# A change to a kernel

A Trainium2 kernel in Tile. Each change is traced through the code before it is run; then its result is given, and at the end why.

## The inputs

From the reference program:

~~~python
kernel_name = 'mk_seq_preln_d1_jaxref_r8_923712'
_drawn_inputs = setup_inputs
def setup_inputs(seed: int=0):
    np.random.seed(seed)
    _w = jnp.asarray
    def _L0_attn_setup():
        import jax, jax.numpy as jnp
        import numpy as np
        D_MODEL = 128
        D_STATE = 16
        D_CONV = 4
        EXPAND = 2
        D_INNER = EXPAND * D_MODEL
        DT_RANK = (D_MODEL + 15) // 16
        BATCH = 2
        SEQLEN = 256
        key = jax.random.key(seed)
        ks = jax.random.split(key, 8)
        s = lambda k, shape, scale: jax.random.normal(k, shape, dtype=jnp.float32) * scale
        return {'x': s(ks[0], (BATCH, SEQLEN, D_MODEL), 1.0), 'W_in': s(ks[1], (D_MODEL, 2 * D_INNER), D_MODEL ** (-0.5)), 'conv_w': s(ks[2], (D_INNER, 1, D_CONV), 0.3), 'conv_b': jnp.zeros((D_INNER,), dtype=jnp.float32), 'W_x': s(ks[3], (D_INNER, DT_RANK + 2 * D_STATE), D_INNER ** (-0.5)), 'W_dt': s(ks[4], (DT_RANK, D_INNER), 2.0 * DT_RANK ** (-0.5)), 'b_dt': s(ks[5], (D_INNER,), 0.1), 'A_log': jnp.log(jnp.tile(jnp.arange(1, D_STATE + 1, dtype=jnp.float32), (D_INNER, 1))), 'D': jnp.ones((D_INNER,), dtype=jnp.float32), 'W_out': s(ks[6], (D_INNER, D_MODEL), D_INNER ** (-0.5))}
    _L0_attn_in = _L0_attn_setup()
    def _L0_ffn_setup():
        import jax, jax.numpy as jnp
        import numpy as np
        B, T, C = (4, 256, 128)
        E, FF, TOPK = (8, 256, 2)
        key = jax.random.key(seed)
        k1, k2, k3, k4 = jax.random.split(key, 4)
        s_in = 1.0 / np.sqrt(C)
        s_ff = 1.0 / np.sqrt(FF)
        return {'x': jax.random.normal(k1, (B, T, C), dtype=jnp.float32), 'gate_w': jax.random.normal(k2, (E, C), dtype=jnp.float32) * s_in, 'w1': jax.random.normal(k3, (E, FF, C), dtype=jnp.float32) * s_in, 'w2': jax.random.normal(k4, (E, C, FF), dtype=jnp.float32) * s_ff}
    _L0_ffn_in = _L0_ffn_setup()
    _d = {'L0_attn_x': _L0_attn_in['x'], 'L0_attn_W_in': _L0_attn_in['W_in'], 'L0_attn_conv_w': _L0_attn_in['conv_w'], 'L0_attn_conv_b': _L0_attn_in['conv_b'], 'L0_attn_W_x': _L0_attn_in['W_x'], 'L0_attn_W_dt': _L0_attn_in['W_dt'], 'L0_attn_b_dt': _L0_attn_in['b_dt'], 'L0_attn_A_log': _L0_attn_in['A_log'], 'L0_attn_D': _L0_attn_in['D'], 'L0_attn_W_out': _L0_attn_in['W_out'], 'L0_ffn_gate_w': _L0_ffn_in['gate_w'], 'L0_ffn_w1': _L0_ffn_in['w1'], 'L0_ffn_w2': _L0_ffn_in['w2']}
    _x0 = _d['L0_attn_x']
    _d['L0_attn_x'] = jax.random.normal(jax.random.fold_in(jax.random.key(seed), 1), (32, 256, 128), dtype=_x0.dtype)
    del _x0
    return _d
def setup_inputs(seed=0):
    import zlib
    import numpy as np
    out = dict(_drawn_inputs(seed))
    spreads = {'L0_attn_conv_b': (0.0, 0.1), 'L0_attn_D': (1.0, 0.2)}
    factors = {'L0_attn_b_dt': 3.332}
    for name, (base, spread) in spreads.items():
        noise = np.random.default_rng([zlib.crc32(name.encode()), seed]).standard_normal(out[name].shape)
        drawn = base * np.exp(spread * noise) if base else spread * noise
        out[name] = jnp.asarray(drawn.astype(out[name].dtype))
    for name, factor in factors.items():
        out[name] = (out[name] * factor).astype(out[name].dtype)
    return out
~~~

## The kernel

This version passes the check below. Lines that stand in the diff are not repeated here, as marked.

~~~python
from contextlib import ExitStack
import concourse.bass as bass
import concourse.tile as tile
from concourse import mybir
# ... lines 5 to 10 stand in the diff
P = 128
BPT = 2
L = 256
TOK = BPT * L
Q = TOK // P
DI = 256
DC = DI // P
NS = 16
NP = NS // 2
RK = 8
KC = 4
PADL = 4
E = 8
FF = 256
# ... lines 25 to 38 stand in the diff
    tc: tile.TileContext,
    x: bass.AP,
    w_in: bass.AP,
    conv_w: bass.AP,
    conv_b: bass.AP,
    w_x: bass.AP,
    w_dt: bass.AP,
    b_dt: bass.AP,
    a_log: bass.AP,
    d_skip: bass.AP,
    w_out: bass.AP,
    gate_t: bass.AP,
    w1_t: bass.AP,
    w2_t: bass.AP,
    out: bass.AP,
):
    nc = tc.nc
    NT = x.shape[0] // TOK
    PSUM = bass.MemoryType.PSUM
    DRAM = bass.MemoryType.DRAM
    cp = ctx.enter_context(tc.tile_pool(name="const", bufs=1))
    pw = ctx.enter_context(tc.tile_pool(name="pw", bufs=2))
    ps_y = ctx.enter_context(tc.tile_pool(name="ps_y", bufs=1, space=PSUM))
    ps_u = ctx.enter_context(tc.tile_pool(name="ps_u", bufs=1, space=PSUM))
    ps_d = ctx.enter_context(tc.tile_pool(name="ps_d", bufs=1, space=PSUM))
    ps_w = ctx.enter_context(tc.tile_pool(name="ps_w", bufs=4, space=PSUM))
# ... lines 65 to 284 stand in the diff
            y = d["y"] = ps_y.tile([P, Q, P], F32, tag="y", name=f"y_{i}_{c}")
# ... lines 286 to 302 stand in the diff
                    start=False,
# ... lines 304 to 322 stand in the diff
                    po[:, q, :],
                    d["yt", c][:, q * P : (q + 1) * P],
                    wo_sb[:, c, :],
# ... lines 326 to 383 stand in the diff
                    pe[:, q, :],
                    hs[:, f, q * P : (q + 1) * P],
                    w2_sb[:, e, f, :],
# ... lines 387 to 394 stand in the diff
                )
            nc.gpsimd.tensor_tensor(x2, x2, sc, ALU.add)
        else:
            for q in range(Q):
# ... lines 399 to 479 stand in the diff
    L0_attn_conv_w,
    L0_attn_conv_b,
    L0_attn_W_x,
    L0_attn_W_dt,
    L0_attn_b_dt,
    L0_attn_A_log,
    L0_attn_D,
    L0_attn_W_out,
    L0_ffn_gate_w,
    L0_ffn_w1,
    L0_ffn_w2,
):
    import numpy as np
    import concourse.bacc as bacc
    from concourse.bass_utils import run_bass_kernel_spmd
    def per_channel(a):
        a = np.asarray(a)
        return np.moveaxis(a.reshape((DC, P) + a.shape[1:]), 0, 1)
    arrays = {
        "x": np.asarray(L0_attn_x).reshape(-1, P),
        "w_in": np.asarray(L0_attn_W_in),
        "conv_w": np.asarray(L0_attn_conv_w).reshape(DI, KC).T,
        "conv_b": per_channel(L0_attn_conv_b),
        "w_x": np.asarray(L0_attn_W_x),
        "w_dt": np.asarray(L0_attn_W_dt),
        "b_dt": np.asarray(L0_attn_b_dt).reshape(1, DI),
        "a_log": per_channel(L0_attn_A_log),
        "d_skip": per_channel(L0_attn_D),
        "w_out": np.asarray(L0_attn_W_out),
        "gate_t": np.asarray(L0_ffn_gate_w).T,
        "w1_t": np.transpose(np.asarray(L0_ffn_w1), (2, 0, 1)),
        "w2_t": np.transpose(np.asarray(L0_ffn_w2).reshape(E, P, FC, P), (3, 0, 2, 1)),
    }
    arrays = {f"in_{k}": np.ascontiguousarray(v) for k, v in arrays.items()}
    nc = bacc.Bacc("TRN2", target_bir_lowering=False, num_devices=1)
    args = [
        nc.dram_tensor(k, v.shape, mybir.dt.from_np(v.dtype), kind="ExternalInput").ap()
        for k, v in arrays.items()
    ]
    o = nc.dram_tensor("out", arrays["in_x"].shape, F32, kind="ExternalOutput").ap()
    with tile.TileContext(nc) as tc:
        mamba_moe_kernel(tc, *args, o)
    r = run_bass_kernel_spmd(nc, [arrays], core_ids=[0])
    return r.results[0]["out"].reshape(np.shape(L0_attn_x))
~~~

## The check

Each version is built for the chip and then run in the instruction-level simulator with its race detector on. The run must end, and the outputs must be finite and agree with the reference within bounds. A version can fail by a data race, a semaphore race, a deadlock, NaN or inf, wrong values, a read of memory that it has not written, or a refusal by the build. The simulator fills memory that was never written with NaN and refuses most reads of bytes that still belong to an earlier tile. Tile gives a tile its slot at its first write; tiles of one tag take their slots in the order in which the code first writes them, while other ready work may be reordered; a deadlock over slots is found when the kernel is built.

## Change 1, to the kernel above

~~~diff
--- before.py
+++ after.py
@@ -5,6 +5,7 @@
 from concourse.masks import make_identity
 from concourse._compat import with_exitstack
 F32 = mybir.dt.float32
+F32R = mybir.dt.float32r
 AF = mybir.ActivationFunctionType
 ALU = mybir.AluOpType
 AX = mybir.AxisListType
@@ -25,14 +26,23 @@
 FC = FF // P
 EPS = 1e-5
 STEPS = DC * NP
-BIG = 3.0e38
+DT0 = 2 * NS
+ONE = DT0 + RK
+HR = 64
+EXP_SET = "natural_log_exp_and_others"
 NDA = 9
 NB = 4
-NC_ = 5
-SILU_AT = 4
-EXP_AT = 10
-MOE_ACT = (1, 4, 6)
-NSMALL = 1.0e-38
+NC_ = 4
+NH = 3
+NHS = 8
+ON_ACT = (0, 1, 2, 7)
+T_YSUM, T_INPUT, T_SCAN = 0.0, 0.1, 0.55
+DECAYS_AT = {
+    0: -2.0, 1: -1.8, 2: -1.0, 3: -0.8, 4: 0.0, 5: 0.2, 6: 1.0, 7: 1.2, 8: 2.3,
+    9: 3.0, 10: 3.2, 11: 4.6, 12: 4.8, 13: 12.0, 14: 13.0, 15: 13.2,
+}
+IN_AT = (21.5, 22.5, 23.5, 24.3, 24.7, 25.3, 25.7, 26.5)
+OUT_AT = (26.7, 27.6, 28.6, 29.6, 30.6, 31.6, 32.6, 33.6)
 @with_exitstack
 def mamba_moe_kernel(
     ctx: ExitStack,
@@ -65,220 +75,273 @@
     dram = ctx.enter_context(tc.tile_pool(name="dram", bufs=2, space=DRAM))
     xq = x.rearrange("(n q p) d -> n p q d", q=Q, p=P)
     oq = out.rearrange("(n q p) d -> n p q d", q=Q, p=P)
-    def load_x(i, name):
-        t = pw.tile([P, Q, P], F32, tag="x", name=f"x_{name}{i}", bufs=3)
-        nc.sync.dma_start(out=t, in_=xq[i])
-        return t
-    x_first = load_x(0, "a")
+    ident = cp.tile([P, P], F32, name="ident")
     w_in_sb = cp.tile([P, 2 * DI], F32, name="w_in_sb")
-    nc.sync.dma_start(out=w_in_sb, in_=w_in)
-    wc_sb = cp.tile([P, KC, DI], F32, name="wc_sb")
-    nc.sync.dma_start(out=wc_sb, in_=conv_w.unsqueeze(0).to_broadcast([P, KC, DI]))
-    DT0 = 2 * NS
-    NR = DT0 + RK + 1
-    wx_sb = cp.tile([P, DC, NR], F32, name="wx_sb")
-    nc.gpsimd.memset(wx_sb[:, :, NR - 1 :], 0.0)
-    wx_v = w_x.rearrange("(c p) n -> p c n", p=P)
-    nc.sync.dma_start(out=wx_sb[:, :, :DT0], in_=wx_v[:, :, RK:])
-    nc.sync.dma_start(out=wx_sb[:, :, DT0 : DT0 + RK], in_=wx_v[:, :, :RK])
+    cb_sb = cp.tile([P, DC], F32, name="cb_sb")
+    wx_sb = cp.tile([P, DC, HR], F32, name="wx_sb")
+    one_sb = cp.tile([P, 1], F32, name="one_sb")
     wdt_sb = cp.tile([P, DI], F32, name="wdt_sb")
-    nc.sync.dma_start(out=wdt_sb[DT0 : DT0 + RK, :], in_=w_dt)
-    nc.sync.dma_start(out=wdt_sb[DT0 + RK : NR, :], in_=b_dt)
-    cb_sb = cp.tile([P, DC], F32, name="cb_sb")
-    nc.scalar.dma_start(out=cb_sb, in_=conv_b)
-    dsk_sb = cp.tile([P, DC], F32, name="dsk_sb")
-    nc.scalar.dma_start(out=dsk_sb, in_=d_skip)
-    al_sb = cp.tile([P, DC, NS], F32, name="al_sb")
-    nc.scalar.dma_start(out=al_sb, in_=a_log)
+    a_sb = cp.tile([P, DC, NS], F32, name="a_sb")
+    dd_sb = cp.tile([P, DC, P], F32, name="dd_sb")
+    mhalf = cp.tile([P, Q], F32, name="mhalf")
+    before = cp.tile([P, E, E], F32, name="before")
     wo_sb = cp.tile([P, DC, P], F32, name="wo_sb")
-    nc.sync.dma_start(out=wo_sb, in_=w_out.rearrange("(c p) m -> p c m", p=P))
-    gt_sb = cp.tile([P, E], F32, name="gt_sb")
-    nc.sync.dma_start(out=gt_sb, in_=gate_t)
-    w1_sb = cp.tile([P, E, FF], F32, name="w1_sb")
-    nc.sync.dma_start(out=w1_sb, in_=w1_t)
     w2_sb = cp.tile([P, E, FC, P], F32, name="w2_sb")
-    nc.sync.dma_start(out=w2_sb, in_=w2_t)
-    ident = cp.tile([P, P], F32, name="ident")
-    make_identity(nc, ident)
-    mhalf = cp.tile([P, Q], F32, name="mhalf")
-    nc.gpsimd.memset(mhalf, -0.5)
-    before = cp.tile([P, E, E], F32, name="before")
-    nc.gpsimd.memset(before, 1.0)
-    nc.gpsimd.affine_select(
-        out=before,
-        in_=before,
-        compare_op=ALU.is_gt,
-        fill=0.0,
-        base=0,
-        pattern=[[1, E], [-1, E]],
-        channel_multiplier=0,
-    )
-    a_sb = cp.tile([P, DC, NS], F32, name="a_sb")
-    nc.scalar.activation(a_sb, al_sb, AF.Exp)
-    nc.vector.tensor_scalar_mul(a_sb, a_sb, -1.0)
-    nc.vector.tensor_mul(
-        wc_sb, wc_sb, w_in_sb[:, :DI].unsqueeze(1).to_broadcast([P, KC, DI])
-    )
-    dd_sb = cp.tile([P, DC, P], F32, name="dd_sb")
-    for c in range(DC):
-        nc.vector.tensor_scalar_mul(dd_sb[:, c, :], ident, dsk_sb[:, c : c + 1])
-    da_bufs = []
-    for k in range(NDA):
-        t = cp.tile([P, 2, BPT, L], F32, name=f"da_{k}", tag=f"da_{k}")
-        nc.gpsimd.memset(t[:, :, :, 0:1], 0.0)
-        da_bufs.append(t)
-    xt_bufs = []
-    for k in range(2):
-        t = cp.tile([P, BPT, PADL + L], F32, name=f"xt_{k}", tag=f"xt_{k}")
-        nc.gpsimd.memset(t[:, :, :PADL], 0.0)
-        xt_bufs.append(t)
+    wc_r = [cp.tile([P, KC, DI], F32R, name=f"wc_r{k}") for k in range(2)]
+    wr_r = [cp.tile([P, DI], F32R, name=f"wr_r{k}") for k in range(2)]
+    w1_r = [cp.tile([P, E, FF], F32R, name=f"w1_r{k}") for k in range(2)]
+    gt_r = [cp.tile([P, E], F32R, name=f"gt_r{k}") for k in range(2)]
+    xt1_r = [cp.tile([P, BPT, PADL + L], F32R, name=f"xt1_r{k}") for k in range(2)]
+    da_bufs = [cp.tile([P, 2, BPT, L], F32, name=f"da_{k}") for k in range(NDA)]
+    PARTS = ((0, 1), (1, 0), (0, 0))
+    def split(parts, src, eng=None):
+        (eng or nc.vector).tensor_copy(parts[0], src)
+        nc.vector.tensor_tensor(parts[1], src, parts[0].bitcast(F32), ALU.subtract)
     def flat(t):
         return t.rearrange("p a b -> p (a b)")
     def psw(name):
         return ps_w.tile([P, TOK], F32, tag="w", name=name)
-    def layernorm(src, name, eng):
-        st = pw.tile([P, Q, 6], F32, tag="st", name=f"st_{name}")
-        mv = pw.tile([P, Q, 2], F32, tag="mv", name=f"mv_{name}")
+    def big(name):
+        return pw.tile([P, DC, TOK], F32, tag="hs", name=name, bufs=NHS)
+    st = {}
+    todo = []
+    def at(time, piece):
+        todo.append((time, len(todo), piece))
+    def load_x(i, what):
+        t = pw.tile([P, Q, P], F32, tag="x", name=f"x{what}_{i}", bufs=2)
+        nc.sync.dma_start(out=t, in_=xq[i])
+        return t
+    def setup_first():
+        st[0] = {"x": load_x(0, "a")}
+        nc.sync.dma_start(out=w_in_sb, in_=w_in)
+        cwb = big("cwb").rearrange("p c (k d) -> p (c k) d", d=DI)
+        nc.scalar.dma_start(out=cwb, in_=conv_w.unsqueeze(0).to_broadcast([P, KC, DI]))
+        nc.scalar.dma_start(out=cb_sb, in_=conv_b)
+        nc.gpsimd.memset(wx_sb, 0.0)
+        wx_v = w_x.rearrange("(c p) n -> p c n", p=P)
+        nc.sync.dma_start(out=wx_sb[:, :, :DT0], in_=wx_v[:, :, RK:])
+        nc.sync.dma_start(out=wx_sb[:, :, DT0 : DT0 + RK], in_=wx_v[:, :, :RK])
+        for r in (DT0, HR + DT0):
+            nc.sync.dma_start(out=wdt_sb[r : r + RK, :], in_=w_dt)
+            nc.sync.dma_start(out=wdt_sb[r + RK : r + RK + 1, :], in_=b_dt)
+        al = pw.tile([P, DC, NS], F32, tag="sm0", name="al", bufs=1)
+        nc.scalar.dma_start(out=al, in_=a_log)
+        dsk = pw.tile([P, DC], F32, tag="sm1", name="dsk", bufs=1)
+        nc.scalar.dma_start(out=dsk, in_=d_skip)
+        nc.gpsimd.memset(mhalf, -0.5)
+        make_identity(nc, ident)
+        for t in xt1_r:
+            nc.gpsimd.memset(t.bitcast(F32)[:, :, :PADL], 0.0)
+        for t in da_bufs:
+            nc.gpsimd.memset(t[:, :, :, 0:1], 0.0)
+        nc.vector.tensor_mul(
+            cwb, cwb, w_in_sb[:, :DI].unsqueeze(1).to_broadcast([P, KC, DI])
+        )
+        split(wc_r, cwb)
+        split(wr_r, w_in_sb[:, DI:])
+        nc.vector.tensor_add(one_sb, ident[:, ONE : ONE + 1], ident[:, HR + ONE : HR + ONE + 1])
+        nc.scalar.preload_act_table_set(EXP_SET)
+        nc.scalar.activation(a_sb, al, AF.Exp)
+        nc.vector.tensor_scalar_mul(a_sb, a_sb, -1.0)
+        for c in range(DC):
+            nc.vector.tensor_scalar_mul(dd_sb[:, c, :], ident, dsk[:, c : c + 1])
+    def setup_rest():
+        nc.sync.dma_start(out=wo_sb, in_=w_out.rearrange("(c p) m -> p c m", p=P))
+        gt = pw.tile([P, E], F32, tag="sm0", name="gt", bufs=1)
+        nc.sync.dma_start(out=gt, in_=gate_t)
+        split(gt_r, gt)
+        for hf in range(2):
+            w1h = big(f"w1h{hf}").rearrange("p c (e f) -> p (c e) f", f=FF)
+            es = slice(hf * E // 2, (hf + 1) * E // 2)
+            nc.sync.dma_start(out=w1h, in_=w1_t[:, es, :])
+            split([t[:, es, :] for t in w1_r], w1h)
+        nc.sync.dma_start(out=w2_sb, in_=w2_t)
+        nc.gpsimd.memset(before, 1.0)
+        nc.gpsimd.affine_select(
+            out=before,
+            in_=before,
+            compare_op=ALU.is_gt,
+            fill=0.0,
+            base=0,
+            pattern=[[1, E], [-1, E]],
+            channel_multiplier=0,
+        )
+    def ln_stats(i, src, what):
+        d = st[i]
+        sta = pw.tile([P, Q, 6], F32, tag="st", name=f"st_{what}{i}")
+        mv = d["mv"] = pw.tile([P, Q, 2], F32, tag="mv", name=f"mv_{what}{i}")
         for q in range(Q):
-            nc.vector.bn_stats(st[:, q, :], src[:, q, :])
+            nc.vector.bn_stats(sta[:, q, :], src[:, q, :])
         for q in range(Q):
-            nc.vector.bn_aggr(mv[:, q, :], st[:, q, :])
-        rs = pw.tile([P, Q], F32, tag="rs", name=f"rs_{name}")
-        ve = pw.tile([P, Q], F32, tag="ve", name=f"ve_{name}")
+            nc.vector.bn_aggr(mv[:, q, :], sta[:, q, :])
+        ve = pw.tile([P, Q], F32, tag="ve", name=f"ve_{what}{i}")
         nc.vector.tensor_scalar_add(ve, mv[:, :, 1], EPS)
+        rs = d["rs"] = pw.tile([P, Q], F32, tag="rs", name=f"rs_{what}{i}")
         nc.gpsimd.tensor_tensor(rs, ve, mhalf, ALU.pow)
-        xn = pw.tile([P, Q, P], F32, tag="xn", name=f"xn_{name}", bufs=1)
+    def ln_apply(i, src, what):
+        d = st[i]
+        mr = pw.tile([P, Q], F32, tag="mr", name=f"mr_{what}{i}")
+        nc.vector.scalar_tensor_tensor(mr, d["mv"][:, :, 0], -1.0, d["rs"], ALU.mult, ALU.mult)
+        xn = d["xn"] = pw.tile([P, Q, P], F32, tag="xn", name=f"xn_{what}{i}", bufs=1)
         for q in range(Q):
-            eng.tensor_scalar(
-                xn[:, q, :], src[:, q, :], mv[:, q, 0:1], rs[:, q : q + 1], ALU.subtract, ALU.mult
+            nc.scalar.activation(
+                xn[:, q, :],
+                src[:, q, :],
+                AF.Identity,
+                bias=mr[:, q : q + 1],
+                scale=d["rs"][:, q : q + 1],
             )
-        return xn
     def transposes(dst, src):
         for q in range(Q):
             nc.tensor.transpose(dst[:, q * P : (q + 1) * P], src[:, q, :], ident)
-    st = {}
-    def stage_a(i):
-        d = st[i] = {}
-        xin = x_first if i == 0 else load_x(i, "a")
-        xn = layernorm(xin, f"a{i}", nc.gpsimd)
-        yield
+    def load_in(i):
+        st[i] = {"x": load_x(i, "a")}
+    def norm1(i):
+        ln_stats(i, st[i]["x"], "a")
+    def norm1_apply(i):
+        ln_apply(i, st[i]["x"], "a")
+    def norm1_t(i):
         pt = psw(f"pt_a{i}")
-        transposes(pt, xn)
-        xt = xt_bufs[i % 2]
-        nc.scalar.copy(xt[:, :, PADL:], pt.rearrange("p (s t) -> p s t", s=BPT))
-        yield
-        d["pc"] = []
-        for c in range(DC):
-            pc = psw(f"pc_{i}_{c}")
-            pcv = pc.rearrange("p (s t) -> p s t", s=BPT)
-            o = PADL - KC + 1
-            for k in range(KC):
+        transposes(pt, st[i]["xn"])
+        v = pt.rearrange("p (s t) -> p s t", s=BPT)
+        nc.scalar.copy(xt1_r[0][:, :, PADL:], v)
+        nc.vector.tensor_tensor(
+            xt1_r[1][:, :, PADL:], v, xt1_r[0].bitcast(F32)[:, :, PADL:], ALU.subtract
+        )
+    def conv(i, c):
+        pc = st[i]["pc", c] = psw(f"pc_{i}_{c}")
+        pcv = pc.rearrange("p (s t) -> p s t", s=BPT)
+        o = PADL - KC + 1
+        k = 0
+        for a, b in PARTS:
+            for j in range(KC):
                 nc.tensor.matmul(
                     pcv,
-                    wc_sb[:, k, c * P : (c + 1) * P],
-                    xt[:, :, o + k : o + k + L],
+                    wc_r[a][:, j, c * P : (c + 1) * P],
+                    xt1_r[b][:, :, o + j : o + j + L],
                     start=(k == 0),
-                    stop=(k == KC - 1),
-                )
-            d["pc"].append(pc)
-            yield
-        d["xt1"] = xt
-    def stage_silu(i):
-        d = st[i]
-        u = d["u"] = pw.tile([P, DC, TOK], F32, tag="u", name=f"u_{i}")
-        for c in range(DC):
-            nc.scalar.activation(u[:, c, :], d["pc"][c], AF.Silu, bias=cb_sb[:, c : c + 1])
-        yield
+                    stop=(k == 3 * KC - 1),
+                )
+                k += 1
+    def silu_u(i, c):
+        u = st[i]["u", c] = pw.tile([P, TOK], F32, tag="u", name=f"u_{i}_{c}", bufs=3)
+        nc.scalar.activation(u, st[i].pop(("pc", c)), AF.Silu, bias=cb_sb[:, c : c + 1])
+    def project(i):
+        d = st[i]
         pd = psw(f"pd_{i}")
         for c in range(DC):
-            nc.tensor.matmul(
-                pd[:NR, :], wx_sb[:, c, :], u[:, c, :], start=(c == 0), stop=(c == DC - 1)
+            for s in range(BPT):
+                nc.tensor.matmul(
+                    pd[s * HR : (s + 1) * HR, :L],
+                    wx_sb[:, c, :],
+                    d["u", c][:, s * L : (s + 1) * L],
+                    start=(c == 0),
+                    stop=(c == DC - 1),
+                    skip_group_check=True,
+                )
+        s_sb = d["s"] = pw.tile([P, L], F32, tag="s", name=f"s_{i}", bufs=1)
+        nc.scalar.activation(s_sb, pd[:, :L], AF.Identity, bias=one_sb)
+        bc = d["bc"] = dram.tile([DT0, TOK], F32, tag="bc", name=f"bc_{i}")
+        for s in range(BPT):
+            nc.sync.dma_start(
+                out=bc[:, s * L : (s + 1) * L], in_=s_sb[s * HR : s * HR + DT0, :]
             )
-        s_sb = d["s"] = pw.tile([NR, TOK], F32, tag="s", name=f"s_{i}", bufs=1)
-        nc.scalar.activation(s_sb, pd[:NR, :], AF.Identity, bias=ident[:NR, NR - 1 : NR])
-        bc = d["bc"] = dram.tile([DT0, TOK], F32, tag="bc", name=f"bc_{i}")
-        nc.sync.dma_start(out=bc, in_=s_sb[:DT0, :])
-        yield
-        g = d["g"] = pw.tile([P, Q, DI], F32, tag="g", name=f"g_{i}")
-        for s in range(BPT):
-            pg = psw(f"pg_{i}_{s}").rearrange("p (h d) -> p h d", h=L // P)
-            for hf in range(L // P):
+    def gates(i, s):
+        d = st[i]
+        if s == 0:
+            d["g"] = pw.tile([P, Q, DI], F32, tag="g", name=f"g_{i}")
+        pg = psw(f"pg_{i}_{s}").rearrange("p (h d) -> p h d", h=L // P)
+        for hf in range(L // P):
+            for k, (a, b) in enumerate(PARTS):
                 nc.tensor.matmul(
                     pg[:, hf, :],
-                    d["xt1"][:, s, PADL + hf * P : PADL + (hf + 1) * P],
-                    w_in_sb[:, DI:],
+                    xt1_r[a][:, s, PADL + hf * P : PADL + (hf + 1) * P],
+                    wr_r[b],
+                    start=(k == 0),
+                    stop=(k == 2),
+                )
+        nc.scalar.activation(d["g"][:, s * (L // P) : (s + 1) * (L // P), :], pg, AF.Silu)
+    def delta_z(i):
+        d = st[i]
+        z = d["z"] = [psw(f"pz_{i}_{c}") for c in range(DC)]
+        for k in range(DC):
+            for s in range(BPT):
+                c = (k + s) % DC
+                r = slice(s * HR + DT0, s * HR + ONE + 1)
+                nc.tensor.matmul(
+                    z[c][:, s * L : (s + 1) * L],
+                    wdt_sb[r, c * P : (c + 1) * P],
+                    d["s"][r, :],
                     start=True,
                     stop=True,
                 )
-            nc.scalar.activation(
-                g[:, s * (L // P) : (s + 1) * (L // P), :], pg, AF.Silu
-            )
-            yield
-    def stage_delta(i):
-        d = st[i]
-        z = []
-        t = pw.tile([P, DC, TOK], F32, tag="hs", name=f"t_{i}", bufs=5)
+        t = d["t"] = pw.tile([P, DC, TOK], F32, tag="t", name=f"t_{i}", bufs=1)
         for c in range(DC):
-            pz = psw(f"pz_{i}_{c}")
-            nc.tensor.matmul(
-                pz, wdt_sb[DT0:NR, c * P : (c + 1) * P], d["s"][DT0:NR, :], start=True, stop=True
-            )
-            nc.scalar.activation(t[:, c, :], pz, AF.Abs)
-            z.append(pz)
-        nc.scalar.activation(t, t, AF.Exp, scale=-1.0)
-        w = pw.tile([P, DC, TOK], F32, tag="hs", name=f"w_{i}", bufs=5)
-        nc.scalar.activation(w, t, AF.Identity, bias=1.0)
-        lw = pw.tile([P, DC, TOK], F32, tag="hs", name=f"lw_{i}", bufs=5)
-        nc.scalar.activation(lw, w, AF.Ln)
-        nc.vector.scalar_tensor_tensor(t, w, 1.0, t, ALU.subtract, ALU.subtract)
-        nc.vector.tensor_tensor(lw, lw, t, ALU.subtract)
+            nc.scalar.activation(t[:, c, :], z[c], AF.Abs)
+    def delta_exp(i):
+        d = st[i]
+        nc.scalar.preload_act_table_set(EXP_SET)
+        nc.scalar.activation(d["t"], d["t"], AF.Exp, scale=-1.0)
         de = d["de"] = pw.tile([P, DC, TOK], F32, tag="de", name=f"de_{i}")
-        for c in range(DC):
-            nc.vector.scalar_tensor_tensor(
-                de[:, c, :], z[c], 0.0, lw[:, c, :], ALU.max, ALU.add
-            )
+        nc.scalar.activation(de, d["t"], AF.Identity, bias=1.0)
+        nc.vector.scalar_tensor_tensor(d["t"], de, 1.0, d["t"], ALU.subtract, ALU.subtract)
+    def delta_ln(i):
+        de = st[i]["de"]
+        nc.scalar.activation(de, de, AF.Ln)
+        nc.vector.tensor_tensor(de, de, st[i]["t"], ALU.subtract)
+    def delta(i, c):
+        de = st[i]["de"]
+        nc.vector.scalar_tensor_tensor(
+            de[:, c, :], st[i]["z"][c], 0.0, de[:, c, :], ALU.max, ALU.add
+        )
     def pair(k):
         return k // NP, (k % NP if k < NP else STEPS - 1 - k)
+    def da_of(i, k):
+        return da_bufs[(i * STEPS + k) % NDA]
     def decays(i, k):
         c, p = pair(k)
-        da = da_bufs[(i * STEPS + k) % NDA]
         de = st[i]["de"][:, c, :].rearrange("p (s t) -> p s t", s=BPT)
         for m in range(2):
             n = 2 * p + m
             nc.scalar.activation(
-                da[:, m, :, 1:], de[:, :, 1:], AF.Exp, scale=a_sb[:, c, n : n + 1]
+                da_of(i, k)[:, m, :, 1:], de[:, :, 1:], AF.Exp, scale=a_sb[:, c, n : n + 1]
             )
     rows = {}
-    def load_rows(i, k):
+    def load_rows(i, k, what):
         _, p = pair(k)
-        for what, nb, back in (("b", NB, NB), ("c", NC_, NC_ - 1)):
-            if k >= NP and k < NP + back:
-                rows[what, i, k] = rows[what, i, STEPS - 1 - k]
-                continue
-            r = pw.tile([P, 2, TOK], F32, tag=f"r{what}", name=f"r{what}_{i}_{k}", bufs=nb)
-            o = (0 if what == "b" else NS) + 2 * p
-            nc.sync.dma_start(
-                out=r, in_=st[i]["bc"][o : o + 2, :].unsqueeze(0).to_broadcast([P, 2, TOK])
-            )
-            rows[what, i, k] = r
+        nb, o = (NB, 0) if what == "b" else (NC_, NS)
+        back = nb if what == "b" else nb - 1
+        if NP <= k < NP + back:
+            rows[what, i, k] = rows[what, i, STEPS - 1 - k]
+            return
+        r = pw.tile([P, 2, TOK], F32, tag=f"r{what}", name=f"r{what}_{i}_{k}", bufs=nb)
+        o += 2 * p
+        nc.sync.dma_start(
+            out=r, in_=st[i]["bc"][o : o + 2, :].unsqueeze(0).to_broadcast([P, 2, TOK])
+        )
+        rows[what, i, k] = r
+    def drive(i, c):
+        du = st[i]["du"] = ps_u.tile([P, TOK], F32, tag="du", name=f"du_{i}_{c}")
+        nc.vector.tensor_mul(du, st[i]["de"][:, c, :], st[i]["u", c])
+    def inputs(i, k):
+        d = st[i]
+        db = d["db"] = ps_d.tile([P, 2, TOK], F32, tag="db", name=f"db_{i}_{k}")
+        nc.vector.tensor_mul(
+            db, d["du"].unsqueeze(1).to_broadcast([P, 2, TOK]), rows["b", i, k]
+        )
     def scan(i, k):
         d = st[i]
-        c, p = pair(k)
-        if k % NP == 0:
-            du = d["du"] = ps_u.tile([P, TOK], F32, tag="du", name=f"du_{i}_{c}")
-            nc.vector.tensor_mul(du, d["de"][:, c, :], d["u"][:, c, :])
-        rb = rows[("b", i, k)]
-        rc = rows[("c", i, k)]
-        db = ps_d.tile([P, 2, TOK], F32, tag="db", name=f"db_{i}_{k}")
-        nc.vector.tensor_mul(db, d["du"].unsqueeze(1).to_broadcast([P, 2, TOK]), rb)
-        h = pw.tile([P, 2, TOK], F32, tag="h", name=f"h_{i}_{k}", bufs=4)
-        da = da_bufs[(i * STEPS + k) % NDA]
+        h = d["h", k] = pw.tile([P, 2, TOK], F32, tag="h", name=f"h_{i}_{k}", bufs=NH)
         nc.vector.tensor_tensor_scan(
-            flat(h), da.rearrange("p a b c -> p (a b c)"), flat(db), 0.0, ALU.mult, ALU.add
+            flat(h),
+            da_of(i, k).rearrange("p a b c -> p (a b c)"),
+            flat(d["db"]),
+            0.0,
+            ALU.mult,
+            ALU.add,
         )
-        nc.gpsimd.tensor_tensor(h, h, rc, ALU.mult)
-        return h
-    def ysum(i, k, h):
+        nc.gpsimd.tensor_tensor(h, h, rows["c", i, k], ALU.mult)
+    def ysum(i, k):
         d = st[i]
         c, p = pair(k)
         if k % NP == 0:
@@ -286,17 +349,17 @@
             for q in range(Q):
                 nc.tensor.matmul(
                     y[:, q, :],
-                    d["u"][:, c, q * P : (q + 1) * P],
+                    d["u", c][:, q * P : (q + 1) * P],
                     dd_sb[:, c, :],
                     start=(q == 0),
                     stop=False,
                     skip_group_check=True,
                 )
-        y = d["y"]
+        h = d.pop(("h", k))
         for m in range(2):
             for q in range(Q):
                 nc.tensor.matmul(
-                    y[:, q, :],
+                    d["y"][:, q, :],
                     h[:, m, q * P : (q + 1) * P],
                     ident,
                     is_transpose=True,
@@ -304,19 +367,20 @@
                     stop=(k % NP == NP - 1 and m == 1),
                     skip_group_check=True,
                 )
-    def gated(i, c):
-        d = st[i]
-        yz = pw.tile([P, Q, P], F32, tag="yz", name=f"yz_{i}_{c}", bufs=1)
+    def gate(i, c):
+        d = st[i]
+        yz = d["yz"] = pw.tile([P, Q, P], F32, tag="yz", name=f"yz_{i}_{c}", bufs=1)
         nc.vector.tensor_mul(yz, d["y"], d["g"][:, :, c * P : (c + 1) * P])
+    def gate_t_(i, c):
         pt = psw(f"pyt_{i}_{c}")
-        transposes(pt, yz)
-        yt = pw.tile([P, TOK], F32, tag=f"yt{c}", name=f"yt_{i}_{c}", bufs=1)
+        transposes(pt, st[i]["yz"])
+        yt = st[i]["yt", c] = pw.tile([P, TOK], F32, tag=f"yt{c}", name=f"yt_{i}_{c}", bufs=1)
         nc.scalar.copy(yt, pt)
-        d["yt", c] = yt
-    def stage_c(i):
-        d = st[i]
-        xin = load_x(i, "c")
-        po = psw(f"po_{i}").rearrange("p (q d) -> p q d", q=Q)
+    def load_res(i):
+        st[i]["x"] = load_x(i, "c")
+    def out_proj(i):
+        d = st[i]
+        po = d["po"] = psw(f"po_{i}").rearrange("p (q d) -> p q d", q=Q)
         for q in range(Q):
             for c in range(DC):
                 nc.tensor.matmul(
@@ -326,58 +390,88 @@
                     start=(c == 0),
                     stop=(c == DC - 1),
                 )
+    def norm2(i):
+        d = st[i]
         x2 = d["x2"] = pw.tile([P, Q, P], F32, tag="x2", name=f"x2_{i}", bufs=2)
-        nc.vector.tensor_add(x2, xin, po)
-        xn = layernorm(x2, f"c{i}", nc.gpsimd)
-        yield
+        nc.vector.tensor_add(x2, d["x"], d["po"])
+        ln_stats(i, x2, "c")
+    def norm2_apply(i):
+        ln_apply(i, st[i]["x2"], "c")
+    def norm2_t(i):
+        d = st[i]
         pt = psw(f"pt_c{i}")
-        transposes(pt, xn)
-        xt = d["xt"] = pw.tile([P, TOK], F32, tag="xt", name=f"xt_c{i}", bufs=1)
-        nc.scalar.copy(xt, pt)
-        yield
+        transposes(pt, d["xn"])
+        xt = d["xt"] = [
+            pw.tile([P, TOK], F32R, tag=f"xt{k}", name=f"xt{k}_{i}", bufs=1) for k in range(2)
+        ]
+        nc.scalar.copy(xt[0], pt)
+        nc.vector.tensor_tensor(xt[1], pt, xt[0].bitcast(F32), ALU.subtract)
+    def router_scores(i):
+        d = st[i]
         psc = psw(f"psc_{i}")[:, : Q * E].rearrange("p (q e) -> p q e", q=Q)
         for q in range(Q):
-            nc.tensor.matmul(
-                psc[:, q, :], xt[:, q * P : (q + 1) * P], gt_sb, start=True, stop=True
-            )
-        s = pw.tile([P, Q, E], F32, tag="sc", name=f"sc_{i}")
+            for k, (a, b) in enumerate(PARTS):
+                nc.tensor.matmul(
+                    psc[:, q, :],
+                    d["xt"][a][:, q * P : (q + 1) * P],
+                    gt_r[b],
+                    start=(k == 0),
+                    stop=(k == 2),
+                )
+        s = d["sc"] = pw.tile([P, Q, E], F32, tag="sc", name=f"sc_{i}")
         nc.vector.tensor_copy(s, psc)
+    def router_rank(i, part):
+        d = st[i]
+        s = d["sc"]
         s_j = s.unsqueeze(2).to_broadcast([P, Q, E, E])
         s_e = s.unsqueeze(3).to_broadcast([P, Q, E, E])
-        gtr = pw.tile([P, Q, E, E], F32, tag="gtr", name=f"gtr_{i}", bufs=1)
-        nc.vector.tensor_tensor(gtr, s_j, s_e, ALU.is_gt)
-        eq = pw.tile([P, Q, E, E], F32, tag="eq", name=f"eq_{i}", bufs=1)
-        nc.vector.tensor_tensor(eq, s_j, s_e, ALU.is_equal)
-        nc.vector.tensor_mul(eq, eq, before.unsqueeze(1).to_broadcast([P, Q, E, E]))
-        nc.vector.tensor_add(gtr, gtr, eq)
-        rank = pw.tile([P, Q, E], F32, tag="rank", name=f"rank_{i}")
-        nc.vector.tensor_reduce(rank, gtr, AX.X, ALU.add)
-        mx = pw.tile([P, Q], F32, tag="mx", name=f"mx_{i}")
-        nc.vector.tensor_reduce(mx, s, AX.X, ALU.max)
-        ex = pw.tile([P, Q, E], F32, tag="ex", name=f"ex_{i}")
-        nc.vector.tensor_sub(ex, s, mx.unsqueeze(2).to_broadcast([P, Q, E]))
-        nc.scalar.activation(ex, ex, AF.Exp)
+        if part == 0:
+            eq = d["eq"] = pw.tile([P, Q, E, E], F32, tag="eq", name=f"eq_{i}", bufs=1)
+            nc.vector.tensor_tensor(eq, s_j, s_e, ALU.is_equal)
+        elif part == 1:
+            eq = d["eq"]
+            nc.vector.tensor_mul(eq, eq, before.unsqueeze(1).to_broadcast([P, Q, E, E]))
+        elif part == 2:
+            gtr = d["gtr"] = pw.tile([P, Q, E, E], F32, tag="gtr", name=f"gtr_{i}", bufs=1)
+            nc.vector.tensor_tensor(gtr, s_j, s_e, ALU.is_gt)
+        elif part == 3:
+            nc.vector.tensor_add(d["gtr"], d["gtr"], d["eq"])
+        elif part == 4:
+            rank = d["rank"] = pw.tile([P, Q, E], F32, tag="rank", name=f"rank_{i}")
+            nc.vector.tensor_reduce(rank, d["gtr"], AX.X, ALU.add)
+        else:
+            mx = pw.tile([P, Q], F32, tag="mx", name=f"mx_{i}")
+            nc.vector.tensor_reduce(mx, s, AX.X, ALU.max)
+            ex = d["ex"] = pw.tile([P, Q, E], F32, tag="ex", name=f"ex_{i}")
+            nc.vector.tensor_sub(ex, s, mx.unsqueeze(2).to_broadcast([P, Q, E]))
+    def router_exp(i):
+        nc.scalar.activation(st[i]["ex"], st[i]["ex"], AF.Exp)
+    def router_weights(i):
+        d = st[i]
         cw = d["cw"] = pw.tile([P, Q, E], F32, tag="cw", name=f"cw_{i}")
-        nc.vector.scalar_tensor_tensor(cw, rank, 2.0, ex, ALU.is_lt, ALU.mult)
+        nc.vector.scalar_tensor_tensor(cw, d["rank"], 2.0, d["ex"], ALU.is_lt, ALU.mult)
         sm = pw.tile([P, Q], F32, tag="sm", name=f"sm_{i}")
         nc.vector.tensor_reduce(sm, cw, AX.X, ALU.add)
         nc.vector.reciprocal(sm, sm)
         nc.vector.tensor_mul(cw, cw, sm.unsqueeze(2).to_broadcast([P, Q, E]))
-        yield
     def moe_in(i, e):
         d = st[i]
-        hs = d["hs", e] = pw.tile([P, FC, TOK], F32, tag="hs", name=f"hs_{i}_{e}", bufs=5)
+        hs = d["hs", e] = big(f"hs_{i}_{e}")
         for f in range(FC):
             pf = psw(f"pf_{i}_{e}_{f}")
-            nc.tensor.matmul(
-                pf, w1_sb[:, e, f * P : (f + 1) * P], d["xt"], start=True, stop=True
-            )
+            for k, (a, b) in enumerate(PARTS):
+                nc.tensor.matmul(
+                    pf,
+                    w1_r[a][:, e, f * P : (f + 1) * P],
+                    d["xt"][b],
+                    start=(k == 0),
+                    stop=(k == 2),
+                )
             nc.scalar.activation(hs[:, f, :], pf, AF.Silu)
     def moe_out(i, e):
         d = st[i]
-        hs = d["hs", e]
-        x2, cw = d["x2"], d["cw"]
-        pe = psw(f"pe_{i}_{e}").rearrange("p (q d) -> p q d", q=Q)
+        hs = d.pop(("hs", e))
+        pe = d["pe", e] = psw(f"pe_{i}_{e}").rearrange("p (q d) -> p q d", q=Q)
         for q in range(Q):
             for f in range(FC):
                 nc.tensor.matmul(
@@ -387,8 +481,12 @@
                     start=(f == 0),
                     stop=(f == FC - 1),
                 )
-        if e in MOE_ACT:
-            sc = pw.tile([P, Q, P], F32, tag="sc_o", name=f"sco_{i}_{e}", bufs=1)
+    def moe_add(i, e):
+        d = st[i]
+        x2, cw = d["x2"], d["cw"]
+        pe = d.pop(("pe", e))
+        if e in ON_ACT:
+            sc = pw.tile([P, Q, P], F32, tag="sco", name=f"sco_{i}_{e}", bufs=1)
             for q in range(Q):
                 nc.scalar.activation(
                     sc[:, q, :], pe[:, q, :], AF.Copy, scale=cw[:, q, e : e + 1]
@@ -399,81 +497,63 @@
                 nc.vector.scalar_tensor_tensor(
                     x2[:, q, :], pe[:, q, :], cw[:, q, e : e + 1], x2[:, q, :], ALU.mult, ALU.add
                 )
-    def stage_moe(i):
-        for e in range(E):
-            moe_in(i, e)
-            if e >= 2:
-                moe_out(i, e - 2)
-            yield
-        for e in (E - 2, E - 1):
-            moe_out(i, e)
-            yield
+    def store(i):
         nc.sync.dma_start(out=oq[i], in_=st[i]["x2"])
         del st[i]
-    def run(g):
-        for _ in g:
-            pass
-    total = NT * STEPS
-    made = [0]
-    def make_decays(upto):
-        while made[0] < min(upto, total):
-            decays(made[0] // STEPS, made[0] % STEPS)
-            made[0] += 1
-    loaded = [0]
-    def make_rows(upto):
-        while loaded[0] < min(upto, total) and "bc" in st.get(loaded[0] // STEPS, {}):
-            load_rows(loaded[0] // STEPS, loaded[0] % STEPS)
-            loaded[0] += 1
-    with tc.manual_schedule(engines={mybir.EngineType.Activation}):
-        run(stage_a(0))
-        run(stage_silu(0))
-        make_rows(NB)
-        stage_delta(0)
-        pend = []
-        for i in range(NT):
-            c_gen = stage_c(i - 1) if i > 0 else iter(())
-            a_gen = stage_a(i + 1) if i + 1 < NT else iter(())
-            silu = None
-            for k in range(STEPS):
-                gk = i * STEPS + k
-                if k < SILU_AT:
-                    make_decays(i * STEPS + SILU_AT - 1 + 2 + 2 * k)
-                elif k >= EXP_AT:
-                    if k == EXP_AT and i + 1 < NT:
-                        stage_delta(i + 1)
-                    make_decays(gk + 3 + (k - EXP_AT) // 2)
-                make_rows(gk + NB)
-                h = scan(i, k)
-                pend.append((i, k, h))
-                if len(pend) > 1:
-                    ysum(*pend.pop(0))
-                    pi, pk, _ = (i, k - 1, None) if k > 0 else (i - 1, STEPS - 1, None)
-                    if pk % NP == NP - 1:
-                        gated(pi, pk // NP)
-                        if pk == STEPS - 1:
-                            next(c_gen, None)
-                if 0 < k < SILU_AT:
-                    next(c_gen, None)
-                    next(a_gen, None)
-                    if k >= 2:
-                        next(a_gen, None)
-                if k == SILU_AT:
-                    run(c_gen)
-                    run(a_gen)
-                    sg = stage_silu(i + 1) if i + 1 < NT else iter(())
-                    mg = stage_moe(i - 1) if i > 0 else iter(())
-                    next(sg, None)
-                if SILU_AT <= k < EXP_AT:
-                    next(mg, None)
-                    next(sg, None)
-                    next(mg, None)
-                elif k >= EXP_AT:
-                    next(mg, None)
-        while pend:
-            ysum(*pend.pop(0))
-        gated(NT - 1, DC - 1)
-        run(stage_c(NT - 1))
-        run(stage_moe(NT - 1))
+    at(-100, setup_first)
+    at(-9.0, setup_rest)
+    for i in range(NT):
+        o = i * STEPS
+        def on(time, fn, *args, o=o, i=i):
+            at(o + time, lambda: fn(i, *args))
+        if i > 0:
+            on(-26.0, load_in)
+        on(-23.3, norm1)
+        on(-21.6, norm1_apply)
+        on(-15.4, norm1_t)
+        on(-12.9, conv, 0)
+        on(-11.9, conv, 1)
+        on(-11.0, silu_u, 0)
+        on(-10.9, silu_u, 1)
+        on(-10.6, project)
+        on(-8.6, gates, 0)
+        on(-8.4, gates, 1)
+        on(-5.9, delta_z)
+        on(-5.0, delta_exp)
+        on(-4.2, delta_ln)
+        on(-3.6, delta, 0)
+        on(-3.3, delta, 1)
+        for k in range(STEPS):
+            on(DECAYS_AT[k], decays, k)
+            on(max(k - NB, -4) + 0.6 if k < NP else k - NB + 0.6, load_rows, k, "b")
+            on(max(k - NC_, -4) + 1.6 if k < NP else k - NC_ + 1.6, load_rows, k, "c")
+            if k % NP == 0:
+                on(k + T_INPUT - 0.05, drive, k // NP)
+            on(k + T_INPUT, inputs, k)
+            on(k + T_SCAN, scan, k)
+            on(k + 2 + T_YSUM, ysum, k)
+        for c in range(DC):
+            e = (c + 1) * NP
+            on(e + 1.2, gate, c)
+            on(e + 1.8, gate_t_, c)
+        on(14.0, load_res)
+        on(18.4, out_proj)
+        on(19.2, norm2)
+        on(20.3, norm2_apply)
+        on(21.0, norm2_t)
+        on(21.6, router_scores)
+        for k in range(6):
+            on(22.2 + 0.4 * k, router_rank, k)
+        on(27.9, router_exp)
+        on(27.95, router_weights)
+        for e in range(E):
+            on(IN_AT[e], moe_in, e)
+            on(OUT_AT[e], moe_out, e)
+            on(max(OUT_AT[e] + 0.7, 28.0), moe_add, e)
+        on(35.0, store)
+    with tc.manual_schedule():
+        for _, _, piece in sorted(todo, key=lambda v: v[:2]):
+            piece()
 def kernel(
     L0_attn_x,
     L0_attn_W_in,
~~~

### Trace

**Step 1. Hunks in order.**
- Constants: `F32R`, `HR = 64`, `ONE = 40`. `NC_` 5→4, `NH = 3` for `h` (was 4), `NHS = 8` for tag `hs` (was 5), and time tables.
- Setup: const tiles declared first. F32R pairs `wc_r`, `wr_r`, `w1_r`, `gt_r`, `xt1_r`. Staging goes through tags `hs`, `sm0`, `sm1`.
- Norms: ScalarE applies them, with new tag `mr`.
- Matmuls: three-part products over `PARTS`. `project` writes two 64-partition halves. `delta_z` uses rows 32:41 and 96:105.
- Tags: `u` is 3 slots of [P, TOK], `s` is [P, L], `t` is its own tag, `xt` is split in two.
- Scan, gate, router and MoE are cut into pieces.
- Driver: pieces sorted by time under `tc.manual_schedule()`.

**Step 2. Setup values.** `cwb` is [P,2,512] viewed as [P,4,256], 1024 elements on each side. `w1h` is viewed likewise, and `es` covers experts 0:4 and 4:8. `wx_sb` is wholly set to 0.0 before columns 0:32 and 32:40 are loaded. `one_sb` adds identity columns 40 and 104, so it is 1 on rows 40 and 104. Each half of `s` therefore carries B, C, the dt rows and a one. Rows 32:41 and 96:105 of `wdt_sb` are loaded by the loop over `r`. No byte in these reads is unwritten.

**Step 3. Split arithmetic.** `split` stores the rounded part, then `ALU.subtract` stores the remainder. `PARTS` gives main×rest, rest×main and main×main. Conv runs k = 0..11, starting at 0 and stopping at `3 * KC - 1` = 11. The gates, scores and `moe_in` start at 0 and stop at 2. The dropped rest×rest term is small. The padding of both `xt1_r` tiles is zeroed through an F32 view; whether the builder accepts that for an F32R operand is not shown.

**Step 4. Does the second half in `project` clear the first?** The order is c0s0, c0s1, c1s0, c1s1. Output partitions are 0:64 and 64:128, which are quadrants 0-1 and 2-3. The Trainium skill's PSUM page clears bits per bank and written quadrant, so each half keeps its sum.

**Step 5. Do the work banks run out?** PSUM holds `y` 1, `du` 1, `db` 2 and `w` 4, 8 banks in all. In steady state, modulo 16, `pz` is live from 10.1 to 12.4/12.7, `pe0` from 10.7 to 12.0 and `pe1` from 11.6 to 12.3. That makes four live tiles at 11.6. The two `pf` tiles at 10.5 are read at once, and the next `pe` comes at 12.6, after `delta(0)` at 12.4. With `pc` live from 3.1 to 5.1, `po` (2.4 to 3.2) and `pt_c` (5.0) also fit. Four suffice.

**Step 6. Ring order elsewhere.**
- `h`: scan 3 at 3.55 needs h0, whose `ysum` is at 2.0. Scan 15 at 15.55 needs h12, summed at 14.0.
- `rb`: row 4 loads at 0.6, after `inputs(0)` at 0.1. Row 12 loads at 8.6, after `inputs(8)` used row 7's tile at 8.1.
- `rc`: row 4 loads at 1.6, after scan 0 at 0.55. Row 11 loads at 8.6, after scan 8 at 8.55.
- `hs`: expert 7 takes the eighth slot at 26.5 and expert 0 frees at 26.7. The next tile starts at 37.5, after the last `moe_out` at 33.6.
- `u`: the next tile's two arrive at 5.0 and 5.1. The current `u0` was last read at 2.0, so at most three are live.
- `y`: gate 0 at 9.2 precedes the new `y` at 10.0; gate 1 at 17.2 precedes 18.0.

No cycle appears in these orders. `cw` at 27.95 also precedes the first `moe_add` at 28.0.

**Step 7. `delta_z` row tiles.** With `c = (k + s) % DC` the four matmuls are: z0 from row 32, z1 from row 96, z1 from row 32, z0 from row 96. The middle two write one bank from different row tiles, back to back, over all 128 output partitions. Is anything ordering them? Both are TensorE instructions. The Trainium skill's PSUM page says writes from different row tiles into one bank × quadrant can collide, and that software must separate them. The disjoint columns 256:512 and 0:256 do not help. No wait is printed between them, so this is a possible bank conflict. Whether the detector models row tiles is not shown.

**Step 8. SBUF space.** Does the growth fit? Bytes per partition, small tiles padded to 32, for `const`:
- `da` 36864, `w1_r` 16384, `w2_sb` 8192, `wc_r` 8192, `xt1_r` 4160, `w_in_sb` 2048, `wr_r` 2048: 77888.
- `wdt_sb`, `dd_sb`, `wo_sb` 3072; `ident` and `wx_sb` 1024; `before` 256; `a_sb` 128: 82368.
- `cb_sb`, `one_sb`, `mhalf` 96; `gt_r` 64: 82528.

For `pw`:
- `hs` 32768, `x` 4096, `g` 8192, `u` 6144, `s` 1024, `t` 4096, `de` 8192: 64512.
- `rb` 16384, `rc` 16384, `h` 12288: 109568.
- `eq` and `gtr` 2048, `yt0` and `yt1` 4096, `xn` 2048, `yz` 2048, `x2` 4096, `xt0` and `xt1` 4096, `sco` 2048: 130048.
- `sm0` 128, `sm1` 32, `st` 192, `mv` 64, `ve`, `rs`, `mr` 192, four [P,Q,E] tags 1024, `mx` and `sm` 128: 131808.

The sum is 82528 + 131808 = 214336.

**Step 9. The limit.** The Trainium skill's SBUF page gives 224 KiB active less 16 KiB of descriptor scratch, which is 208 KiB or 212992 bytes. The total is 1344 bytes above. Without any padding, the 16-byte tags `ve`, `rs`, `mr`, `mx`, `sm` return 160 bytes, and `cb_sb`, `one_sb`, `mhalf`, `sm1` return 92 more. The excess stays above 1000. The old version sums to roughly 194600, so its pass says nothing about this edge. Both pools stay open for the whole kernel through `ctx.enter_context`, so no region is shared.

**Step 10. Weighing.** The slot orders and values traced hold. Two faults remain: the space excess, which the build meets on every schedule, and the row-tile pair in `delta_z`, which is possible in a run. The space excess comes first. The doubt is whether the allocator really reserves the full 16 KiB. The forecast is a refusal by the build for lack of SBUF space.

Verdict before the run: the build refuses it (chance of passing: 32 in 100).

### Result

The version was refused by the build.

~~~text
ValueError: Not enough space for pool "pw" with 128.71875 kb per partition, max_allocated=0 in MemoryType.SB. There was 127.25 kb per partition left
  Pool allocated at kernel.py:70
  line 601, in kernel: mamba_moe_kernel(tc, *args, o)
~~~

## Trying a fix

Steps 8 and 9 found it. Pool `pw` asks for 128.71875 kb, exactly their 131808 bytes, against 127.25 kb left: 1504 bytes too many. A repair must free that much; `sco` is 2048 bytes and can use the slot of `yz`, equal in shape and never live together.

~~~diff
--- before.py
+++ after.py
@@ -487,5 +487,5 @@
         pe = d.pop(("pe", e))
         if e in ON_ACT:
-            sc = pw.tile([P, Q, P], F32, tag="sco", name=f"sco_{i}_{e}", bufs=1)
+            sc = pw.tile([P, Q, P], F32, tag="yz", name=f"sco_{i}_{e}", bufs=1)
             for q in range(Q):
                 nc.scalar.activation(
~~~

`pw` falls to 129760 bytes, 126.71875 kb, and fits with 544 bytes over. Modulo 16, `yz` is live from 9.2 to 9.8 and 1.2 to 1.8; `sc` is written and read within `moe_add` at 12.0, 12.3, 13.3 and 2.3. The lives never interleave, so the single slot adds no cycle. The remaining risk is what the refusal hid: the row-tile pair in `delta_z`, the F32R padding and the accuracy of the split products. A pass is likelier than not. Chance of passing: 77 in 100.

The patched version failed with a data race.

~~~text
PsumBankConflict: PSUM bank conflict (core 0): PE WRITE(pz_0_1_270) and the earlier PE WRITE(pz_0_1_270) both use PSUM bank 6, partitions 0-31, and nothing orders them: the earlier instruction is PE instruction #46 and engine PE is only synchronized with PE instructions through #32. PSUM collision: two Tensor Engine matmuls from different row tiles (stationary operands at SBUF partitions 96 and 32, tiling mode 32x128) write the same PSUM bank quadrant (partitions 0-127 and 0-127) without ordering. The PE array runs different row tiles of one tiling mode concurrently; on trn2 this is NRT error 1004 (PSUM_COLLISION) at 4 or more fp32 columns per matmul and silently wrong sums at 1-2 columns. Order the two with a semaphore wait, or put them on different banks. (neuron-cc's scheduler fences such pairs, in a pass concourse does not run; Tile serializes the accesses to each PSUM bank.)
[cut]
~~~

### A second try, on top of the first

The first fault is gone: the space refusal no longer appears, and a fault it hid, the pair of step 7, now shows. The message names bank 6, tile `pz_0_1`, and stationary operands at partitions 96 and 32. In `delta_z`, `c = (k + s) % DC` sends half 1 (row 96) into z1 at k = 0 and half 0 (row 32) into z1 at k = 1; z0 likewise takes rows 32 and 96. Disjoint columns do not separate them, and queue order does not order different row tiles. Each row tile needs a bank of its own. Letting `z[s]` hold both channel blocks of half `s` supplies that with the same two tiles and no wait. The readers, `AF.Abs` and `delta`, must then walk the halves. `project` has one row tile of 128 rows and is not affected.

~~~diff
--- before.py
+++ after.py
@@ -264,5 +264,5 @@
     def delta_z(i):
         d = st[i]
-        z = d["z"] = [psw(f"pz_{i}_{c}") for c in range(DC)]
+        z = d["z"] = [psw(f"pz_{i}_{s}") for s in range(BPT)]
         for k in range(DC):
             for s in range(BPT):
@@ -270,5 +270,5 @@
                 r = slice(s * HR + DT0, s * HR + ONE + 1)
                 nc.tensor.matmul(
-                    z[c][:, s * L : (s + 1) * L],
+                    z[s][:, c * L : (c + 1) * L],
                     wdt_sb[r, c * P : (c + 1) * P],
                     d["s"][r, :],
@@ -277,6 +277,7 @@
                 )
         t = d["t"] = pw.tile([P, DC, TOK], F32, tag="t", name=f"t_{i}", bufs=1)
-        for c in range(DC):
-            nc.scalar.activation(t[:, c, :], z[c], AF.Abs)
+        for s in range(BPT):
+            zv = z[s].rearrange("p (c t) -> p c t", c=DC)
+            nc.scalar.activation(t[:, :, s * L : (s + 1) * L], zv, AF.Abs)
     def delta_exp(i):
         d = st[i]
@@ -290,9 +291,8 @@
         nc.scalar.activation(de, de, AF.Ln)
         nc.vector.tensor_tensor(de, de, st[i]["t"], ALU.subtract)
-    def delta(i, c):
-        de = st[i]["de"]
-        nc.vector.scalar_tensor_tensor(
-            de[:, c, :], st[i]["z"][c], 0.0, de[:, c, :], ALU.max, ALU.add
-        )
+    def delta(i, s):
+        de = st[i]["de"][:, :, s * L : (s + 1) * L]
+        zv = st[i]["z"][s].rearrange("p (c t) -> p c t", c=DC)
+        nc.vector.scalar_tensor_tensor(de, zv, 0.0, de, ALU.max, ALU.add)
     def pair(k):
         return k // NP, (k % NP if k < NP else STEPS - 1 - k)
~~~

Row 32 now writes only `z[0]` and row 96 only `z[1]`, so within one `delta_z` no bank meets two row tiles. The two tiles keep their lives and free times, and SBUF use is unchanged. Both `delta` pieces, at -3.6 and -3.3, precede the first decays at -2.0 and `drive` at 0.05, so each channel block is complete when read. The views have equal shapes of 2 by 256. What remains is a later fault that the stop at this pair hid, or values out of bounds. Chance of passing: 84 in 100.

The patched version passed the check.

The run confirms that both faults are cured for the check; the patched version was not run on a chip. Once the first `moe_add` has run, sharing the `yz` slot makes `gate` wait for an earlier `moe_add` on ScalarE, and such a `moe_add` wait for an earlier `gate_t_`; `drive(0)` now needs both `delta` pieces. The second try's "Each row tile needs a bank of its own" goes too far: the message also allows a semaphore wait. Nothing of the change is undone.

## Why change 1 failed

The rule that decides the refusal comes from the build: the padded tag slots of a pool must fit in what the earlier open pools leave. Before the change, `const` at 68128 and `pw` at 126464 bytes made 194592, which left room.

The second fault has its own rule, from the Trainium skill's PSUM page: different row tiles must not write one quadrant of one bank at the same time. The old `stage_delta` made one matmul per bank, all from the row group at 32.

On a chip. The build refuses this version, so no program exists and nothing reaches a chip.

The trace in hindsight. Steps 8 and 9 decided the refusal, step 7 the second fault. Step 8's `pw` sum is exact. Step 9 is right that the space runs out but false where it says "1344 bytes above": the shortfall was 1504, because the space left was 160 bytes less than 212992 − 82528 gives. Nothing printed explains those 160.

Step 10's doubt about the reserve is settled: slightly more than 16 KiB was unavailable. Step 3's doubt about the F32 view of the float32r padding is settled for the builder by the patched version, which keeps it. Step 7's pair was real, and its doubt is settled too: once the space fault was gone, the detector reported it.

To carry over. When a change adds or enlarges SBUF tiles or adds buffers to tags, sum every open SBUF pool in padded bytes, slots times largest tile, and compare the sum with about 212,800 bytes (here the 82528 of `const` plus the 127.25 kb that the build reported left for `pw`): the patched version passed only 544 bytes below the limit. Then check that no quadrant of a PSUM bank is written from two row tiles of one tiling mode without a wait or an explicit drain between them; disjoint columns do not help.
